# A change to a kernel

A Trainium2 kernel in raw Bass for eight cores. Each change is traced through the code before it is run; then its result is given, and at the end why.

## The inputs

From the reference program:

~~~python
kernel_name = 'mk_xattn_ffn_d2_seqx_r4_f62a4c'
~~~

The reference program's inputs, by name, type and shape, before any split over the cores:

~~~text
x: float32 [8, 256, 256]
ctx_1024: float32 [8, 256, 256]
mask_BxSxS2_bf0: bool [8, 256, 256]
L0_xattn_Wq: float32 [256, 256]
L0_xattn_bq: float32 [256]
L0_xattn_Wk: float32 [256, 256]
L0_xattn_bk: float32 [256]
L0_xattn_Wv: float32 [256, 256]
L0_xattn_bv: float32 [256]
L0_xattn_Wo: float32 [256, 256]
L0_xattn_bo: float32 [256]
L0_xattn_rel_k_table: float32 [33, 16]
L0_xattn_rel_v_table: float32 [33, 16]
L0_ffn_W_router: float32 [256, 4]
L0_ffn_W1: float32 [4, 256, 1024]
L0_ffn_b1: float32 [4, 1024]
L0_ffn_Wo: float32 [1024, 256]
L0_ffn_bo: float32 [256]
L0_ffn_ln_gamma: float32 [256]
L0_ffn_ln_beta: float32 [256]
L1_xattn_Wq: float32 [256, 256]
L1_xattn_Wk: float32 [256, 256]
L1_xattn_Wv: float32 [256, 256]
L1_xattn_Wout: float32 [256, 256]
L1_xattn_b_out: float32 [256]
L1_ffn_weight: float32 [256, 256]
~~~

## The kernel

This version passes the check below. Parts that the changes do not touch are left out, as marked.

~~~python
from contextlib import ExitStack
import numpy as np
import concourse.bass as bass
from concourse import mybir
F32 = mybir.dt.float32
BF16 = mybir.dt.bfloat16
U8 = mybir.dt.uint8
ALU = mybir.AluOpType
ACT = mybir.ActivationFunctionType
AX = mybir.AxisListType
NCORES = 8
P = 128
S, D = 256, 256
H = 16
DK = D // H
H8 = H // 2
T = S // P
C = D // P
E, I = 4, 1024
IC = I // P
R = 16
PARTS = 3
MASKED = 1.0e30
LN_EPS = 1e-5
FFN_EPS = 1e-12
BIT_EPS = 1e-8
ROUND = 1.5 * 2.0 ** 23
ROWS = 32
RG = P // ROWS
G = H // RG
STEPS = ROWS - DK
BAND = 2 * R - 1
JB = 3 * R
WIN = ROWS + JB - 1
MARGIN = R - 1
KPAD = MARGIN + S + 2 * R + 1
SCR = P * (WIN + 1)
PASSES = 4
PAIRS = H // 2
N_PAIRS = PASSES * PAIRS
S_RING, W_RING, WT_RING = 3, 3, 6
TILE = (1, 0)
KEYS = (S, S, S, P)
WARM_UP = 9
SETUP_PACKS = {
# ... lines 46 to 50 left out
CONTEXT_PACKS = {
# ... lines 52 to 54 left out
LATE_PACK = dict(wo0=C * D, wq1=C * D, wo1=C * D, wb=C * D, wr=C * E)
CONSTS = dict(ident=P, mask_q=S, step_k=S, step_v=T * STEPS, tail_mask=JB - BAND, parity=2, firsts=E)
def offsets(pack, at=0):
    out = {}
    for name, n in pack.items():
        out[name] = (at, n)
        at += n
    return out, at
def heads_of(n):
    layer, hp = n // (2 * PAIRS), n % PAIRS
    if layer == 0:
        g = 2 * (hp // RG)
        return (RG * g + hp % RG, RG * (g + 1) + hp % RG)
    return (2 * hp, 2 * hp + 1)
def wt_slot(n):
    return n + n // RG
ON_SCALAR = (0, 3, 4, 9, 10, 12, 15, 16, 17, 18, 21, 22, 23, 24, 25, 28, 29, 30, 31)
SLOTS_ON_SCALAR = {wt_slot(n) for n in ON_SCALAR}
def copies(slot):
    by_scalar = sum(i in SLOTS_ON_SCALAR for i in range(slot + 1))
    return slot + 1 - by_scalar, by_scalar
ORDER_TABLE = """
# ... lines 77 to 114 left out
ORDER = [(step, int(n)) for step, n in (entry.split() for entry in ORDER_TABLE.replace("\n", ",").split(",") if entry.strip())]
NORM_KIND = {"ffn_stats": 1, "ffn_out": 2, "l1_stats": 3, "x3_stats": 4}
NORM_ORDER = [0, 1] + [T * NORM_KIND[step] + t for step, t in ORDER if step in NORM_KIND]
def norm_count(n):
    return NORM_ORDER.index(n) + 1
def _program(nc, x, mask, consts, packs, late, rows_in, b1, w1_in, wf_in, out):
    with ExitStack() as stack:
        def sb(name, shape, dt=F32):
            return stack.enter_context(nc.sbuf_tensor(name, shape, dt))
        def sem(name):
            return stack.enter_context(nc.semaphore(name))
        def dram(name, shape):
            return nc.dram_tensor(name, shape, F32, kind="Internal").ap()
        const_mem = sb("const_mem", [P, sum(CONSTS.values())])
        const_at, _ = offsets(CONSTS)
        def const(name):
            at, n = const_at[name]
            return const_mem[:, at:at + n]
# ... lines 133 to 146 left out
        def setup(name):
            return setup_at[name]
        def chunks(ap, c=C):
            return ap.rearrange("p (c d) -> p c d", c=c)
# ... lines 151 to 154 left out
        def late_w(name):
            at, n = late_at[name]
            return late_mem[:, at:at + n].rearrange("p (c d) -> p c d", c=C)
# ... lines 158 to 178 left out
        band_T = [m.rearrange("p (m q) -> p m q", m=6) for m in (start_mem[:, 0:6 * P], rel1_flat[:, late_at1:late_at1 + 6 * P])]
        fn_T = [chunks(m) for m in (start_mem[:, 6 * P:8 * P], rel1_flat[:, late_at1 + 6 * P:late_at1 + 8 * P])]
        gelu_T = w0_flat[:, 1024:1024 + IC * P].rearrange("p (i s) -> p i s", i=IC)
        q1 = w0_flat[:, 2048:2048 + T * 2 * C * P].rearrange("p (t a o s) -> p t a o s", t=T, a=2, o=C)
        n2_T = chunks(w0_flat[:, 4096:4096 + C * P])
        oh_T = w0_flat[:, 4096 + C * P:4096 + (C + 1) * P].bitcast(BF16).rearrange("p (t s) -> p t s", t=T)
        k0 = sb("k0", [P, RG, G, S])
        k1 = sb("k1", [P, RG, C, S])
        v0 = sb("v0", [P, T, H, ROWS])
        v1 = sb("v1", [P, T, H, ROWS])
        q_plain, XT = chunks(start_mem[:, 0:C * S]), chunks(start_mem[:, C * S:])
        q0 = sb("q0", [P, G, S])
        band = sb("band", [P, T, C, JB, H8])
        sm = sb("sm", [P, S_RING, 2, S])
        wt = sb("wt", [P, WT_RING, T, 2, P])
        wt_flat = wt[:, :, :, :, :].rearrange("p n k i q -> p (n k i q)")
        step_bk = chunks(wt_flat[:, 0:2 * S], 2)
        mx = sb("mx", [P, PASSES, H])
        sums = sb("sums", [P, PASSES, H])
# ... lines 198 to 202 left out
        mask_add = sb("mask_add", [P, T, S])
        def tokens(name):
            return sb(name, [P, T, D])
        X, XN, X1, FN, Y, X2, N2 = [tokens(n) for n in ("X", "XN", "X1", "FN", "Y", "X2", "N2")]
        XB, XG, FB, XB2, X3 = X, X1, FN, X2, Y
        o_ext = [o_ext0[:, :, :], Y[:, :, :].rearrange("p t (g q) -> p (t g) q", q=P)]
        k1_plain = N2
        NORMS = 5 * T
        st6, mv, rs = sb("st6", [P, NORMS, 6]), sb("mv", [P, NORMS, 2]), sb("rs", [P, NORMS])
        oh, lg, lmax = sb("oh", [P, P]), sb("lg", [P, E]), sb("lmax", [P, 2])
        am = sb("am", [P, T, 3])
        a_q, a_qT = start_mem[:, 0:D // 2].bitcast(BF16), chunks(start_mem[:, D // 2:D].bitcast(BF16))
        wsum, wscale = sb("wsum", [P, 2]), sb("wscale", [P, 1])
        ones, minus_half = sb("ones", [P, 1]), sb("minus_half", [P, 1])
        gate = sb("gate", [P, N_PAIRS + NORMS])
        PS = stack.enter_context(nc.psum_tensor("PS", [P, 8, 512], F32))
        PT, PO, SIDE_A, SIDE_B = 3, 5, 6, 7
        XT_BANK, Q_BANK, K0_BANK = (3, 7), ((4, 2), (3, 1)), (0, 4)
        K1_BANK, V1_BANK = 2, 0
        OUT = (SIDE_A, SIDE_B)
        CHAIN_A, CHAIN_B = (SIDE_A, 0), (SIDE_B, 1)
        DOWN, N2T, Q1 = ((2, 0), (SIDE_A, 0)), ((PT, 0), (SIDE_A, C * P)), ((PT + 1, 0), (SIDE_B, 0))
        def bank(n):
            return PS[:, n, :]
        def wait_copied(engine, slot):
            for signal, count in zip(wt_sbuf, copies(slot)):
                if count:
                    engine.wait_ge(signal, count)
        def copy_of(n):
            nk = KEYS[n // PAIRS] // P
            return wt[:, n % WT_RING, 0:nk, :, :], bank(PT + wt_slot(n) % 2).rearrange("p (i k q) -> p k i q", i=2, k=T)[:, 0:nk, :, :]
        def part(at, n):
            return PS[:, at[0], at[1]:at[1] + n]
        e_scr = [dram(f"e_scr{t}", (SCR * H,)) for t in range(T)]
        w_scr = [dram(f"w_scr{t}", (SCR * H,)) for t in range(T)]
        def skewed(scr, first=0, last=JB):
            return bass.AP(scr.tensor, first * H8, [[(WIN + 1) * H8, P], [SCR * H8, C], [1, (last - first) * H8]])
        def window(scr, g, first=0, halves=C):
            return bass.AP(scr.tensor, (first * SCR + ROWS * g * WIN + ROWS * g) * H8, [[WIN * H8, ROWS], [SCR * H8, halves], [1, WIN * H8]])
        x_loaded = [sem(f"x_loaded{u}") for u in range(T)]
# ... lines 243 to 245 left out
        b1_loaded, mask_loaded, w1_loaded, wf_loaded = sem("b1_loaded"), sem("mask_loaded"), sem("w1_loaded"), sem("wf_loaded")
        scr_zeroed, stored = sem("scr_zeroed"), sem("stored")
        band_written = [sem(f"band_written{t}") for t in range(T)]
        rel_loaded = [sem(f"rel_loaded{t}") for t in range(T)]
        w_written = [sem(f"w_written{t}") for t in range(T)]
        band_loaded = [sem(f"band_loaded{t}") for t in range(T)]
        k0_zeroed, k1_zeroed, w0_zeroed, v1_zeroed = [sem(f"k0_zeroed{half}") for half in range(2)], sem("k1_zeroed"), sem("w0_zeroed"), sem("v1_zeroed")
        k1_spread = sem("k1_spread")
        var_ready, rs_ready = sem("var_ready"), sem("rs_ready")
        ones_made = sem("ones_made")
        zeros_made, pool_consts, pool_order, dve_order = sem("zeros_made"), sem("pool_consts"), sem("pool_order"), sem("dve_order")
        xn_ready, xT_psum, xT_sbuf = sem("xn_ready"), sem("xT_psum"), sem("xT_sbuf")
        q1_sbuf = sem("q1_sbuf")
        q_psum, q_sbuf, qr_psum, band_copied, tail_made = sem("q_psum"), sem("q_sbuf"), sem("qr_psum"), sem("band_copied"), sem("tail_made")
        bd_ready, mx_ready, qx_psum, q0_ready = sem("bd_ready"), sem("mx_ready"), sem("qx_psum"), sem("q0_ready")
        k0_ready = [sem(f"k0_ready{half}") for half in range(2)]
        k0_psum, v0_psum, v0_ready = sem("k0_psum"), sem("v0_psum"), sem("v0_ready")
        k1_psum, k1_ready, v1_psum, v1_ready = sem("k1_psum"), sem("k1_ready"), sem("v1_psum"), sem("v1_ready")
        wscale_ready = sem("wscale_ready")
        abs_made, wb_ready, xb_ready, mask_ready = sem("abs_made"), sem("wb_ready"), sem("xb_ready"), sem("mask_ready")
        scores_psum, scored, exped, wt_psum, weighed = [sem(n) for n in ("scores_psum", "scored", "exped", "wt_psum", "weighed")]
# ... lines 267 to 276 left out
        block = stack.enter_context(nc.Block())
        def of_tile(u):
            return slice(TILE[u] * P, (TILE[u] + 1) * P)
        def tile(ap, u):
            return ap[of_tile(u), :]
        @block.sync
        def _(sp):
            def load_pack(n):
                sp.dma_start(pack_at[n], packs[n]).then_inc(pack_loaded[n], 16)
            for u in range(T):
                sp.dma_start(X[:, u, :], tile(x, u)).then_inc(x_loaded[u], 16)
            sp.dma_start(const_mem[:, :], consts).then_inc(const_loaded, 16)
            for n in ("q", "k", "c", "x"):
                load_pack(n)
            sp.dma_start(b1_sb[:, :], b1.rearrange("e (c i) -> (e c) i", i=E * I // P)).then_inc(b1_loaded, 16)
            sp.wait_ge(k0_zeroed[0], 1)
            for u in range(T):
                sp.dma_start(skewed(e_scr[u], JB, WIN + 1), k0[:, 0, 0:2, :]).then_inc(scr_zeroed, 16)
            def windows(u, origin):
                for g in range(RG):
                    k = TILE[u] * P + ROWS * g - origin
                    yield g, slice(ROWS * g, ROWS * (g + 1)), slice(k, k + WIN)
            for u in range(T):
                sp.wait_ge(band_copied, u + 1)
                sp.wait_ge(tail_made, u + 1)
                sp.dma_start(skewed(e_scr[u]), band[:, u, :, :, :].rearrange("p o j h -> p o (j h)")).then_inc(band_written[u], 16)
                sp.wait_ge(zeros_made, u + 1)
                sp.wait_ge(scr_zeroed, 16 * T)
                sp.wait_ge(band_written[u], 16)
                for g, queries, keys in windows(u, 0):
                    sp.dma_start(rel[u][queries, :, keys, :].rearrange("p o k h -> p o (k h)"), window(e_scr[u], g)).then_inc(rel_loaded[u], 16)
            load_pack("v")
            load_pack("r")
            sp.dma_start(late_mem[:, :], late).then_inc(late_loaded, 16)
            for u in range(T):
                sp.dma_start(mask_u8[:, u, :], tile(mask, u)).then_inc(mask_loaded, 16)
            sp.wait_ge(b1_zeroed, 1)
            for i in range(PARTS):
                sp.wait_ge(b1_split, 2 * i + 1)
                sp.dma_start(b1_parts[ROWS * i:ROWS * i + E, :], b1_cut[:, i, :]).then_inc(b1_ready, 16)
            for step, u in ORDER:
                if step == "unload" and u < 2 * T:
                    t, half = u // 2, u % 2
                    sp.wait_ge(exped, RG * (u + 1))
                    for g, queries, keys in windows(t, MARGIN - key0[t]):
                        sp.dma_start(window(w_scr[t], g, half, 1), probs0[t][queries, half:half + 1, keys, :].rearrange("p o k h -> p o (k h)")).then_inc(w_written[t], 16)
                    sp.wait_ge(w_written[t], 16 * RG * (half + 1))
                    sp.dma_start(band[:, t, half, :, :].rearrange("p j h -> p (j h)"),
                                 bass.AP(w_scr[t].tensor, half * SCR * H8, [[(WIN + 1) * H8, P], [1, JB * H8]])).then_inc(band_loaded[t], 16)
                    if u == 2 * T - 1:
                        sp.wait_ge(k1_ready, 1)
                        sp.wait_ge(k1_zeroed, 1)
                        for r in range(RG):
                            own = slice(ROWS * r, ROWS * (r + 1))
                            sp.dma_start(k1[own, r, :, :], k1_plain[own, :, :]).then_inc(k1_spread, 16)
                elif step == "finish":
                    sp.wait_ge(out_ready, u + 1)
                    sp.dma_start(tile(out, u), N2[:, u, :]).then_inc(stored, 16)
            sp.wait_ge(stored, 16 * T)
        @block.gpsimd
        def _(pool):
            Gp = nc.gpsimd
            def deviation(n):
                pool.wait_ge(var_ready, norm_count(n))
                Gp.tensor_tensor(rs[:, n:n + 1], rs[:, n:n + 1], minus_half[:, :], ALU.pow).then_inc(rs_ready, 1)
            Gp.memset(ones[:, :], 1.0).then_inc(ones_made, 1)
            Gp.memset(minus_half[:, :], -0.5).then_inc(ones_made, 1)
            Gp.memset(k0[:, 2:RG, :, :], 0.0).then_inc(k0_zeroed[1], 1)
            Gp.memset(w0[:, :, S:, :], 0.0).then_inc(w0_zeroed, 1)
            pool.wait_ge(ones_made, 2)
            for u in range(T):
                deviation(u)
            Gp.memset(rel0[:, :, :, :], 0.0).then_inc(zeros_made, 1)
            Gp.memset(rel1[:, :, :, :], 0.0).then_inc(zeros_made, 1)
            Gp.memset(v1[:, :, :, :], 0.0).then_inc(v1_zeroed, 1)
            Gp.memset(k1[:, :, :, :], 0.0).then_inc(k1_zeroed, 1)
            pool.wait_ge(const_loaded, 16)
            Gp.tensor_copy(v0[:, :, :, DK:ROWS], step_v.unsqueeze(2).broadcast_to([P, T, H, STEPS])).then_inc(pool_consts, 1)
            Gp.tensor_copy(ident_bf[:, :], ident).then_inc(pool_consts, 1)
            Gp.memset(b1_parts[:, :], 0.0).then_inc(b1_zeroed, 1)
            Gp.memset(oh[:, :], 0.0).then_inc(oh_zeroed, 1)
            pool.wait_ge(b1_loaded, 16)
            for i in range(PARTS):
                Gp.tensor_copy(b1_cut[:, i, :], b1_sb[:, :]).then_inc(b1_split, 1)
                if i + 1 < PARTS:
                    pool.wait_ge(b1_split, 2 * i + 1)
                    Gp.tensor_tensor(b1_sb[:, :], b1_sb[:, :], b1_cut[:, i, :], ALU.subtract).then_inc(b1_split, 1)
                    pool.wait_ge(b1_split, 2 * i + 2)
            pool.wait_ge(pack_loaded["r"], 16)
            Gp.tensor_tensor(dv[:, :, :].rearrange("p a b -> p (a b)"), setup("dv_plus"), setup("dv_minus"), ALU.subtract).then_inc(pool_consts, 1)
            Gp.tensor_tensor(mxv[:, :, :].rearrange("p a b -> p (a b)"), setup("mxv_plus"), setup("mxv_minus"), ALU.subtract).then_inc(pool_consts, 1)
            pool.wait_ge(pool_consts, 4)
            pool.wait_ge(v0_ready, 1)
            pool.wait_ge(k0_ready[1], 2 * RG)
            def load_expert(e):
                pool.dma_start(w1[:, e, :, :], w1_in[e].rearrange("(c p) i -> p c i", p=P)).then_inc(w1_loaded, 16)
            load_expert(0)
            pool.wait_ge(w_written[0], 16 * RG * C)
            pool.dma_start(rows[:, :, :].rearrange("p r d -> p (r d)"), rows_in.partition_broadcast(P)).then_inc(rows_loaded, 16)
            for e in range(1, E):
                load_expert(e)
            pool.wait_ge(rows_loaded, 16)
            pool.wait_ge(xn_ready, T)
            Gp.tensor_tensor(XB[:, :, :], X[:, :, :], rows[:, BO0:BO0 + 1, :].broadcast_to([P, T, D]), ALU.add).then_inc(xb_ready, 1)
            pool.wait_ge(mask_loaded, 16 * T)
            Gp.tensor_scalar(mask_add[:, :, :], mask_u8[:, :, :], MASKED, None, ALU.mult).then_inc(pool_order, 1)
            pool.wait_ge(pool_order, 1)
            for u in range(T):
                Gp.affine_select(out=mask_add[:, u, :], in_=mask_add[:, u, :], compare_op=ALU.is_ge, fill=MASKED,
                                 base=TILE[u] * P, pattern=[[-1, S]], channel_multiplier=1).then_inc(mask_ready, 1)
            def add_row(dst, src, row, t):
                return Gp.tensor_tensor(dst[:, t, :], src[:, t, :], rows[:, row, :], ALU.add)
            for step, t in ORDER:
# ... lines 390 to 399 left out
                elif step == "l1_in":
                    pool.wait_ge(n2_ready, t + 1)
                    add_row(XB2, X2, BO1, t).then_inc(xb2_ready, 1)
        @block.scalar
        def _(act):
            A = nc.scalar
            def copy(dst, src):
                return A.activation(dst, src, ACT.Copy)
            for u in range(T):
                act.wait_ge(xT_psum, u + 1)
                copy(XT[:, :, of_tile(u)], chunks(bank(XT_BANK[u])[:, 0:C * P])).then_inc(xT_sbuf, 1)
            act.wait_ge(pack_loaded["q"], 16)
            for u in range(T):
                act.wait_ge(q_psum, C * u + 1)
                A.activation(q_plain[:, 0, of_tile(u)], bank(Q_BANK[u][0])[:, 0:P], ACT.Identity, bias=setup("bq")[:, 0:1]).then_inc(q_sbuf, 1)
            for t in range(T):
                act.wait_ge(qr_psum, t + 1)
                copy(band[:, t, :, 0:BAND, :], bank(5 + t).rearrange("p (o r h) -> p o r h", o=C, h=H8)[:, :, 0:BAND, :]).then_inc(band_copied, 1)
            for half in range(2):
                act.wait_ge(k0_zeroed[half], 1)
            act.wait_ge(pack_loaded["k"], 16)
            act.wait_ge(k0_psum, 2)
            for r in range(RG):
                own = slice(ROWS * r, ROWS * (r + 1))
                for g in range(2, G):
                    A.activation(k0[own, r, g, :], chunks(bank(K0_BANK[1]))[own, g - 2, :], ACT.Identity, bias=setup("bk")[own, g:g + 1]).then_inc(k0_ready[1], 1)
            for step, n in ORDER:
                if step == "scores":
                    a = n // PAIRS
                    act.wait_ge(scored, n + 1)
                    if n == 0:
                        act.wait_ge(w0_zeroed, 1)
                    if n - W_RING >= T * PAIRS:
                        act.wait_ge(wt_psum, wt_slot(n - W_RING) + 1)
                    for i, h in enumerate(heads_of(n)):
                        nk = KEYS[a]
# ... lines 436 to 439 left out
                elif step == "probs_T" and n in ON_SCALAR:
                    act.wait_ge(wt_psum, wt_slot(n) + 1)
                    if n >= WT_RING:
                        act.wait_ge(weighed, (n - WT_RING) // RG + 1)
                    copy(*copy_of(n)).then_inc(wt_sbuf[1], 1)
                elif step == "keys1":
                    act.wait_ge(k1_psum, 1)
                    copy(k1_plain[:, :, :], chunks(bank(K1_BANK))).then_inc(k1_ready, 1)
                elif step == "values1":
                    act.wait_ge(v1_psum, 1)
                    act.wait_ge(v1_zeroed, 1)
                    for a in range(2):
                        ins = copy(v1[:, :, :, :].rearrange("p k (h a) d -> p k h a d", a=2)[:, :, :, a, a * DK:(a + 1) * DK],
                                   bank(V1_BANK).rearrange("p (k h a d) -> p k h a d", k=T, a=2, d=DK)[:, :, :, a, :])
                    ins.then_inc(v1_ready, 1)
                elif step == "band_T":
                    act.wait_ge(bandT_psum, n + 1)
                    copy(band_T[n][:, 0:4, :], bank(CHAIN_A[n]).rearrange("p (m q) -> p m q", m=4))
                    copy(band_T[n][:, 4:6, :], bank(CHAIN_B[n])[:, 0:2 * P].rearrange("p (m q) -> p m q", m=2)).then_inc(bandT_sbuf, 1)
                elif step == "ffn_in":
                    act.wait_ge(fnT_psum, n + 1)
                    copy(fn_T[n], bank(CHAIN_A[n])[:, 0:C * P].rearrange("p (c s) -> p c s", c=C)).then_inc(fnT_sbuf, 1)
                elif step == "gelu":
                    act.wait_ge(h_psum, (n + 1) * IC // 2)
                    half = n % 2
                    if n >= 2:
                        act.wait_ge(ffn_psum, n - 1)
                    A.activation(gelu_T[:, half * 4:half * 4 + 4, :], bank(SIDE_A + half).rearrange("p (i s) -> p i s", i=4), ACT.Gelu).then_inc(gelu_done, 1)
                elif step == "l1_in":
# ... lines 469 to 471 left out
        def _(dve):
            V = nc.vector
            done = [0]
            def after(ins):
                done[0] += 1
                ins.then_inc(dve_order, 1)
                dve.wait_ge(dve_order, done[0])
            def norm_stats(src, n):
                after(V.bn_stats(st6[:, n, :], src))
                V.memset(gate[:, n:n + 1], 0.0)
                after(V.bn_aggr(mv[:, n, :], st6[:, n, :]))
                V.tensor_scalar(rs[:, n:n + 1], mv[:, n, 1:2], FFN_EPS if n // T == NORM_KIND["ffn_out"] else LN_EPS, None, ALU.add).then_inc(var_ready, 1)
            def normed(dst, src, n):
                dve.wait_ge(rs_ready, norm_count(n))
                return V.tensor_scalar(dst, src, mv[:, n, 0:1], rs[:, n:n + 1], ALU.subtract, ALU.mult)
            V.memset(k0[:, 0:2, :, :], 0.0).then_inc(k0_zeroed[0], 1)
            for u in range(T):
                dve.wait_ge(x_loaded[u], 16)
                norm_stats(X[:, u, :], u)
            for u in range(T):
                normed(XN[:, u, :], X[:, u, :], u).then_inc(xn_ready, 1)
            dve.wait_ge(pack_loaded["q"], 16)
            V.tensor_tensor(setup("bd_plus"), setup("bd_plus"), setup("bd_minus"), ALU.subtract).then_inc(bd_ready, 1)
            for u in range(T):
                dve.wait_ge(q_psum, C * u + 2)
                V.tensor_scalar(q_plain[:, 1, of_tile(u)], bank(Q_BANK[u][1])[:, 0:P], setup("bq")[:, 1:2], None, ALU.add).then_inc(q1_sbuf, 1)
            dve.wait_ge(const_loaded, 16)
            dve.wait_ge(pack_loaded["k"], 16)
            for g in range(2):
                ins = V.tensor_scalar(step_bk[:, g, :], step_k, setup("bk")[:, g:g + 1], None, ALU.add)
            after(ins)
            def clipped(u):
                dve.wait_ge(band_copied, u + 1)
                for o in range(C):
                    last = bank(5 + u).rearrange("p (o r h) -> p o r h", o=C, h=H8)[:, o, BAND:BAND + 1, :]
                    ins = V.tensor_tensor(band[:, u, o, BAND:JB, :], last.broadcast_to([P, JB - BAND, H8]),
                                          tail_mask.unsqueeze(2).broadcast_to([P, JB - BAND, H8]), ALU.mult)
                ins.then_inc(tail_made, 1)
            clipped(0)
            dve.wait_ge(pack_loaded["x"], 16)
            V.tensor_tensor(setup("mx_plus"), setup("mx_plus"), setup("mx_minus"), ALU.subtract).then_inc(mx_ready, 1)
            after(V.tensor_tensor(setup("vrow_a"), setup("vrow_a"), setup("vrow_b"), ALU.add))
            dve.wait_ge(scr_zeroed, 16 * T)
            for half in range(2):
                dve.wait_ge(k0_zeroed[half], 1)
            for half in range(2):
                if half == 0:
                    dve.wait_ge(k0_psum, 1)
                    for r in range(RG):
                        own = slice(ROWS * r, ROWS * (r + 1))
                        V.tensor_tensor(k0[own, r, 0:2, :], chunks(bank(K0_BANK[0]))[own, :, :], step_bk[own, :, :], ALU.add).then_inc(k0_ready[0], 1)
                    clipped(1)
                dve.wait_ge(qx_psum, half + 1)
                V.tensor_tensor(q0[:, 2 * half:2 * half + 2, :], chunks(bank((7, 3)[half])), mask_q.unsqueeze(1).broadcast_to([P, 2, S]), ALU.mult).then_inc(q0_ready, 1)
            def ternary_weight():
                dve.wait_ge(wscale_ready, 1)
                after(V.reciprocal(wsum[:, 1:2], wscale[:, :]))
                after(V.tensor_scalar(wb, wb, wsum[:, 1:2], ROUND, ALU.mult, ALU.add))
                after(V.tensor_scalar(wb, wb, -ROUND, 1.0, ALU.add, ALU.min))
                V.tensor_scalar(wb_bf[:, :, :], wb, -1.0, None, ALU.max).then_inc(wb_ready, 1)
            for step, n in ORDER:
                if step == "scores":
# ... lines 534 to 540 left out
                            dve.wait_ge(mask_ready, T)
                    if n >= S_RING:
                        dve.wait_ge(exped, n - S_RING + 1)
                    V.memset(gate[:, NORMS + n:NORMS + n + 1], 0.0)
                    for i, h in enumerate(heads_of(n)):
                        added = rel[u][:, h // H8, MARGIN:MARGIN + S, h % H8] if a < T else mask_add[:, u, 0:nk]
                        ins = V.tensor_tensor_reduce(out=sm[:, n % S_RING, i, 0:nk], in0=bank(n % S_RING)[:, i * S:i * S + nk], in1=added, scale=1.0,
                                                     scalar=3.0e38, op0=ALU.add, op1=ALU.min, accum_out=mx[:, a, h:h + 1])
                    ins.then_inc(scored, 1)
                elif step == "values0":
                    dve.wait_ge(v0_psum, 1)
                    V.tensor_tensor(v0[:, :, :, 0:DK], bank(5).rearrange("p (k h d) -> p k h d", k=T, d=DK),
                                    setup("vrow_a").rearrange("p (h d) -> p h d", d=DK).unsqueeze(1).broadcast_to([P, T, H, DK]), ALU.add).then_inc(v0_ready, 1)
                elif step == "probs_T" and n not in ON_SCALAR:
                    dve.wait_ge(wt_psum, wt_slot(n) + 1)
                    if n >= WT_RING:
                        dve.wait_ge(weighed, (n - WT_RING) // RG + 1)
                    V.tensor_copy(*copy_of(n)).then_inc(wt_sbuf[0], 1)
                elif step == "sums":
# ... lines 560 to 624 left out
                elif step == "ffn_out":
# ... lines 626 to 631 left out
                    dve.wait_ge(xg_ready, n + 1)
                    V.scalar_tensor_tensor(out=X2[:, n, :], in0=Y[:, n, :], scalar=rs[:, 4 + n:5 + n], in1=XG[:, n, :], op0=ALU.mult, op1=ALU.add).then_inc(x2_ready, 1)
                elif step == "l1_stats":
                    dve.wait_ge(x2_ready, n + 1)
                    norm_stats(X2[:, n, :], 6 + n)
                elif step == "l1_in":
                    if n == 0:
                        dve.wait_ge(k1_spread, 16 * RG)
                    normed(N2[:, n, :], X2[:, n, :], 6 + n).then_inc(n2_ready, 1)
                elif step == "l1_q":
                    dve.wait_ge(q1_psum, n + 1)
                    for a in range(2):
                        ins = V.tensor_scalar(q1[:, n, a, :, :], part(Q1[n], C * P).rearrange("p (o s) -> p o s", o=C), parity[:, a:a + 1], None, ALU.mult)
                    if n == 0:
                        V.tensor_scalar(wscale[:, :], bank(PT + 1)[:, C * P:C * P + 1], 1.0 / (D * D), BIT_EPS, ALU.mult, ALU.add).then_inc(wscale_ready, 1)
                    ins.then_inc(q1_ready, 1)
                    if n == 0:
                        ternary_weight()
                elif step == "out1":
                    dve.wait_ge(y1_psum, n + 1)
                    dve.wait_ge(xb2_ready, n + 1)
                    V.tensor_tensor(X3[:, n, :], bank(OUT[n])[:, 2 * P:4 * P], XB2[:, n, :], ALU.add).then_inc(x3_ready, 1)
                elif step == "x3_stats":
                    dve.wait_ge(x3_ready, n + 1)
# ... lines 656 to 679 left out
        def _(pe):
            TE = nc.tensor
            def accumulate(dst, pairs, **kw):
                for i, (lhsT, rhs) in enumerate(pairs):
                    ins = TE.matmul(dst, lhsT, rhs, start=i == 0, stop=i == len(pairs) - 1, **kw)
                return ins
            def keep_warm(free_bank, products):
                for _ in range(products):
                    TE.matmul(bank(free_bank)[:, 0:P], ones[:, :].broadcast_to([P, P]), ones[:, :].broadcast_to([P, P]), start=True, stop=True)
# ... lines 689 to 702 left out
            def band_scores(u):
                pe.wait_ge(q_sbuf, u + 1)
                pe.wait_ge(q1_sbuf, u + 1)
                for o in range(C):
                    ins = TE.matmul(bank(5 + u)[:, o * D:(o + 1) * D], q_plain[:, o, of_tile(u)], setup("bd_plus"), start=True, stop=True)
                ins.then_inc(qr_psum, 1)
# ... lines 709 to 711 left out
            def keys0(half):
                for gg in range(2):
                    g = 2 * half + gg
                    ins = accumulate(bank(K0_BANK[half])[:, gg * S:(gg + 1) * S], [(wk0[:, c, g * P:(g + 1) * P], ctxT[:, c, :]) for c in range(C)] + [(ident, step_k)] * half)
                ins.then_inc(k0_psum, 1)
# ... lines 717 to 724 left out
            def values(dst, w):
                for kt in range(T):
                    ins = accumulate(dst[:, kt * D:(kt + 1) * D], [(ctxT[:, c, kt * P:(kt + 1) * P], w[:, c, :]) for c in range(C)])
                return ins
            for step, n in ORDER:
                if step == "scores":
                    a = n // PAIRS
                    u, nk = a % T, KEYS[a]
                    if n == 0:
                        pe.wait_ge(q0_ready, 1)
                        pe.wait_ge(k0_ready[0], RG)
                    elif n == RG:
                        pe.wait_ge(q0_ready, 2)
                        pe.wait_ge(k0_ready[1], 2 * RG)
                    elif n == T * PAIRS:
                        pe.wait_ge(k1_spread, 16 * RG)
                        pe.wait_ge(v1_ready, 1)
                    if n % PAIRS == 0 and a >= T:
                        pe.wait_ge(q1_ready, u + 1)
                    if n >= S_RING:
                        pe.wait_ge(scored, n - S_RING + 1)
                    for i, h in enumerate(heads_of(n)):
                        if a < T:
                            q, k = q0[:, h // RG, of_tile(u)], k0[:, h % RG, h // RG, :]
                        else:
                            q, k = q1[:, u, h % 2, h // H8, :], k1[:, h % H8 // 2, h // H8, 0:nk]
                        ins = TE.matmul(bank(n % S_RING)[:, i * S:i * S + nk], q, k, start=True, stop=True)
                    ins.then_inc(scores_psum, 1)
                elif step == "values0":
                    pe.wait_ge(band_copied, 1)
                    pe.wait_ge(tail_made, 1)
                    values(bank(5), wv0).then_inc(v0_psum, 1)
                elif step == "keys1":
                    pe.wait_ge(pack_loaded["v"], 16)
                    pe.wait_ge(scored, T * PAIRS - 1)
                    for o in range(C):
                        ins = accumulate(bank(K1_BANK)[:, o * S:(o + 1) * S], [(wk1[:, c, o * P:(o + 1) * P], ctxT[:, c, :]) for c in range(C)])
                    ins.then_inc(k1_psum, 1)
                elif step == "values1":
                    pe.wait_ge(scored, T * PAIRS)
                    values(bank(V1_BANK), wv1).then_inc(v1_psum, 1)
                elif step == "probs_T":
                    a = n // PAIRS
                    slot = wt_slot(n)
                    pe.wait_ge(exped, n + 1)
                    if slot >= 2:
                        wait_copied(pe, slot - 2)
                    elif slot == 1:
                        pe.wait_ge(k0_ready[1], 2 * RG)
                    for i, h in enumerate(heads_of(n)):
                        for kt in range(KEYS[a] // P):
                            src = probs0[a][:, h // H8, key0[a] + kt * P:key0[a] + (kt + 1) * P, h % H8] if a < T else probs1[:, n % W_RING, i, kt * P:(kt + 1) * P]
                            ins = TE.transpose(bank(PT + slot % 2)[:, (i * T + kt) * P:(i * T + kt + 1) * P], src, ident)
                    ins.then_inc(wt_psum, 1)
                elif step == "weigh":
                    a, half = n // 2, n % 2
                    wait_copied(pe, wt_slot(RG * n + RG - 1))
                    if n == 0:
                        pe.wait_ge(v0_ready, 1)
                        pe.wait_ge(pool_consts, 1)
                    else:
                        pe.wait_ge(unloaded, n)
                    nk = KEYS[a] // P
                    for i in range(2):
                        for kt in range(nk):
                            for r in range(RG):
                                pair = RG * n + r
                                h = heads_of(pair)[i]
                                g = h // RG if a < T else half
                                v = (v0 if a < T else v1)[:, kt, h, :]
                                first, last = kt == 0 and (a < T or i == 0), kt == nk - 1 and (a < T or i == 1)
                                ins = TE.matmul(bank(PO)[ROWS * r:ROWS * (r + 1), g * P:(g + 1) * P], v, wt[:, pair % WT_RING, kt, i, :],
                                                start=first, stop=last, skip_group_check=True)
                    ins.then_inc(weighed, 1)
                elif step == "inverse":
                    slot, half = n * (RG + 1) + RG, n % 2
                    pe.wait_ge(inv_ready, n + 1)
                    wait_copied(pe, slot - 2)
                    TE.transpose(bank(PT + slot % 2)[:, 0:P], inv[:, half * H8:(half + 1) * H8, :].rearrange("p h d -> p (h d)"), ident).then_inc(wt_psum, 1)
                elif step == "band_T":
                    if n == 1:
# ... lines 806 to 885 left out
def image(a):
    return np.ascontiguousarray(a.reshape(-1, P, a.shape[1]).transpose(1, 0, 2).reshape(P, -1))
def constants():
    part, q = np.arange(P), np.arange(S)
    d, b = part % ROWS, part % ROWS - DK
    k = np.arange(S)
    mask_q = np.where(d[:, None] < DK, 1.0, q[None, :] // R == b[:, None])
    step_k = np.where(d[:, None] < DK, 0.0, k[None, :] >= R * b[:, None] + BAND)
    step_v = (np.arange(T)[None, :, None] * P + part[:, None, None]) >= R * np.arange(STEPS)[None, None, :] + BAND
    tail_mask = (part % R)[:, None] + np.arange(BAND, JB)[None, :] < JB - 2
    parity = np.where((part // DK % 2)[:, None] == np.arange(2)[None, :], -DK ** -0.5, 0.0)
    firsts = np.broadcast_to(np.arange(E, 0, -1), (P, E))
    made = dict(ident=np.eye(P), mask_q=mask_q, step_k=step_k, step_v=step_v.reshape(P, -1), tail_mask=tail_mask, parity=parity, firsts=firsts)
    return np.concatenate([made[n] for n in CONSTS], axis=1).astype(np.float32)
def kernel(**inputs):
# ... lines 901 to 904 left out
    last = 2 * R
    def zeros(*shape):
        return np.zeros(shape, np.float32)
# ... lines 908 to 913 left out
        half, r = h // RG, h % RG
# ... lines 915 to 927 left out
    bk = zeros(H, ROWS)
# ... lines 929 to 946 left out
    for core in range(NCORES):
        own = {"x": np.ascontiguousarray(w["x"][core]), "mask": np.ascontiguousarray(w["mask_BxSxS2_bf0"][core])}
# ... lines 949 to 953 left out
    def given(n):
        a = maps[0][f"in_{n}"]
        return nc.dram_tensor(f"in_{n}", a.shape, mybir.dt.from_np(a.dtype), kind="ExternalInput").ap()
    result = nc.dram_tensor("out", (S, D), F32, kind="ExternalOutput").ap()
# ... lines 958 to 962 left out
~~~

## The check

Each version is built for the chip and then run in the instruction-level simulator with its race detector on. The run must end, and the outputs must be finite and agree with the reference within bounds. A version can fail by a data race, a semaphore race, a deadlock, NaN or inf, wrong values, a read of memory that it has not written, or a refusal by the build. The simulator fills memory that was never written with NaN and refuses most reads of bytes that still belong to an earlier tile. The race detector takes semaphore waits and drains, with what follows from them, as order. Queue order serves between TensorE's matmuls and transposes, except in the row-tile case below; on another engine it does not order a compute instruction's write after an earlier compute instruction's read, whatever the distance. It also counts as data races, when nothing orders them, two engines on one PSUM bank and 32-partition quadrant, reads included; two matmuls from different row tiles of one tiling mode into one bank and quadrant; and two Pool instructions in which different Q7 cores both read or both write the same 16 partitions, the cores being counted from each operand's start partition. A wait on an engine's compute instruction covers its earlier compute instructions. Most reads of SBUF or PSUM bytes last written under another tensor's name are refused, padding included.

## Change 1, to the kernel above

~~~diff
--- before.py
+++ after.py
@@ -63,9 +63,18 @@
 def heads_of(n):
     layer, hp = n // (2 * PAIRS), n % PAIRS
     if layer == 0:
-        g = 2 * (hp // RG)
-        return (RG * g + hp % RG, RG * (g + 1) + hp % RG)
-    return (2 * hp, 2 * hp + 1)
+        return (2 * hp, 2 * hp + 1)
+    first = 4 * (hp // 2) + hp % 2
+    return (first, first + 2)
+def row_group(n, h):
+    return h % RG if n < T * PAIRS else h % H8 // 2
+def half_bank(n, i):
+    at = 2 * (n % S_RING) + i
+    return at % S_RING, at // S_RING
+def place_of(layer, half, r, turn):
+    if layer == 0:
+        return 2 * turn + r // 2, r % 2, RG * (2 * half + turn) + r
+    return 2 * (r // 2) + turn, r % 2, H8 * half + 2 * r + turn
 def wt_slot(n):
     return n + n // RG
 ON_SCALAR = (0, 3, 4, 9, 10, 12, 15, 16, 17, 18, 21, 22, 23, 24, 25, 28, 29, 30, 31)
@@ -182,8 +191,8 @@
         q1 = w0_flat[:, 2048:2048 + T * 2 * C * P].rearrange("p (t a o s) -> p t a o s", t=T, a=2, o=C)
         n2_T = chunks(w0_flat[:, 4096:4096 + C * P])
         oh_T = w0_flat[:, 4096 + C * P:4096 + (C + 1) * P].bitcast(BF16).rearrange("p (t s) -> p t s", t=T)
-        k0 = sb("k0", [P, RG, G, S])
-        k1 = sb("k1", [P, RG, C, S])
+        k0 = sb("k0", [P, G, S])
+        k1 = sb("k1", [P, C, S])
         v0 = sb("v0", [P, T, H, ROWS])
         v1 = sb("v1", [P, T, H, ROWS])
         q_plain, XT = chunks(start_mem[:, 0:C * S]), chunks(start_mem[:, C * S:])
@@ -206,7 +215,6 @@
         X, XN, X1, FN, Y, X2, N2 = [tokens(n) for n in ("X", "XN", "X1", "FN", "Y", "X2", "N2")]
         XB, XG, FB, XB2, X3 = X, X1, FN, X2, Y
         o_ext = [o_ext0[:, :, :], Y[:, :, :].rearrange("p t (g q) -> p (t g) q", q=P)]
-        k1_plain = N2
         NORMS = 5 * T
         st6, mv, rs = sb("st6", [P, NORMS, 6]), sb("mv", [P, NORMS, 2]), sb("rs", [P, NORMS])
         oh, lg, lmax = sb("oh", [P, P]), sb("lg", [P, E]), sb("lmax", [P, 2])
@@ -224,6 +232,9 @@
         DOWN, N2T, Q1 = ((2, 0), (SIDE_A, 0)), ((PT, 0), (SIDE_A, C * P)), ((PT + 1, 0), (SIDE_B, 0))
         def bank(n):
             return PS[:, n, :]
+        def scores_at(n, i):
+            b, half = half_bank(n, i)
+            return bank(b)[:, half * S:(half + 1) * S]
         def wait_copied(engine, slot):
             for signal, count in zip(wt_sbuf, copies(slot)):
                 if count:
@@ -249,8 +260,7 @@
         rel_loaded = [sem(f"rel_loaded{t}") for t in range(T)]
         w_written = [sem(f"w_written{t}") for t in range(T)]
         band_loaded = [sem(f"band_loaded{t}") for t in range(T)]
-        k0_zeroed, k1_zeroed, w0_zeroed, v1_zeroed = [sem(f"k0_zeroed{half}") for half in range(2)], sem("k1_zeroed"), sem("w0_zeroed"), sem("v1_zeroed")
-        k1_spread = sem("k1_spread")
+        w0_zeroed, v1_zeroed = sem("w0_zeroed"), sem("v1_zeroed")
         var_ready, rs_ready = sem("var_ready"), sem("rs_ready")
         ones_made = sem("ones_made")
         zeros_made, pool_consts, pool_order, dve_order = sem("zeros_made"), sem("pool_consts"), sem("pool_order"), sem("dve_order")
@@ -289,9 +299,9 @@
             for n in ("q", "k", "c", "x"):
                 load_pack(n)
             sp.dma_start(b1_sb[:, :], b1.rearrange("e (c i) -> (e c) i", i=E * I // P)).then_inc(b1_loaded, 16)
-            sp.wait_ge(k0_zeroed[0], 1)
-            for u in range(T):
-                sp.dma_start(skewed(e_scr[u], JB, WIN + 1), k0[:, 0, 0:2, :]).then_inc(scr_zeroed, 16)
+            sp.wait_ge(v1_zeroed, 1)
+            for u in range(T):
+                sp.dma_start(skewed(e_scr[u], JB, WIN + 1), v1[:, 0, :, :].rearrange("p h d -> p (h d)")).then_inc(scr_zeroed, 16)
             def windows(u, origin):
                 for g in range(RG):
                     k = TILE[u] * P + ROWS * g - origin
@@ -323,12 +333,6 @@
                     sp.wait_ge(w_written[t], 16 * RG * (half + 1))
                     sp.dma_start(band[:, t, half, :, :].rearrange("p j h -> p (j h)"),
                                  bass.AP(w_scr[t].tensor, half * SCR * H8, [[(WIN + 1) * H8, P], [1, JB * H8]])).then_inc(band_loaded[t], 16)
-                    if u == 2 * T - 1:
-                        sp.wait_ge(k1_ready, 1)
-                        sp.wait_ge(k1_zeroed, 1)
-                        for r in range(RG):
-                            own = slice(ROWS * r, ROWS * (r + 1))
-                            sp.dma_start(k1[own, r, :, :], k1_plain[own, :, :]).then_inc(k1_spread, 16)
                 elif step == "finish":
                     sp.wait_ge(out_ready, u + 1)
                     sp.dma_start(tile(out, u), N2[:, u, :]).then_inc(stored, 16)
@@ -341,15 +345,12 @@
                 Gp.tensor_tensor(rs[:, n:n + 1], rs[:, n:n + 1], minus_half[:, :], ALU.pow).then_inc(rs_ready, 1)
             Gp.memset(ones[:, :], 1.0).then_inc(ones_made, 1)
             Gp.memset(minus_half[:, :], -0.5).then_inc(ones_made, 1)
-            Gp.memset(k0[:, 2:RG, :, :], 0.0).then_inc(k0_zeroed[1], 1)
             Gp.memset(w0[:, :, S:, :], 0.0).then_inc(w0_zeroed, 1)
             pool.wait_ge(ones_made, 2)
             for u in range(T):
                 deviation(u)
             Gp.memset(rel0[:, :, :, :], 0.0).then_inc(zeros_made, 1)
             Gp.memset(rel1[:, :, :, :], 0.0).then_inc(zeros_made, 1)
-            Gp.memset(v1[:, :, :, :], 0.0).then_inc(v1_zeroed, 1)
-            Gp.memset(k1[:, :, :, :], 0.0).then_inc(k1_zeroed, 1)
             pool.wait_ge(const_loaded, 16)
             Gp.tensor_copy(v0[:, :, :, DK:ROWS], step_v.unsqueeze(2).broadcast_to([P, T, H, STEPS])).then_inc(pool_consts, 1)
             Gp.tensor_copy(ident_bf[:, :], ident).then_inc(pool_consts, 1)
@@ -367,7 +368,7 @@
             Gp.tensor_tensor(mxv[:, :, :].rearrange("p a b -> p (a b)"), setup("mxv_plus"), setup("mxv_minus"), ALU.subtract).then_inc(pool_consts, 1)
             pool.wait_ge(pool_consts, 4)
             pool.wait_ge(v0_ready, 1)
-            pool.wait_ge(k0_ready[1], 2 * RG)
+            pool.wait_ge(k0_ready[1], 2)
             def load_expert(e):
                 pool.dma_start(w1[:, e, :, :], w1_in[e].rearrange("(c p) i -> p c i", p=P)).then_inc(w1_loaded, 16)
             load_expert(0)
@@ -415,14 +416,10 @@
             for t in range(T):
                 act.wait_ge(qr_psum, t + 1)
                 copy(band[:, t, :, 0:BAND, :], bank(5 + t).rearrange("p (o r h) -> p o r h", o=C, h=H8)[:, :, 0:BAND, :]).then_inc(band_copied, 1)
-            for half in range(2):
-                act.wait_ge(k0_zeroed[half], 1)
             act.wait_ge(pack_loaded["k"], 16)
             act.wait_ge(k0_psum, 2)
-            for r in range(RG):
-                own = slice(ROWS * r, ROWS * (r + 1))
-                for g in range(2, G):
-                    A.activation(k0[own, r, g, :], chunks(bank(K0_BANK[1]))[own, g - 2, :], ACT.Identity, bias=setup("bk")[own, g:g + 1]).then_inc(k0_ready[1], 1)
+            for g in range(2, G):
+                A.activation(k0[:, g, :], chunks(bank(K0_BANK[1]))[:, g - 2, :], ACT.Identity, bias=setup("bk")[:, g:g + 1]).then_inc(k0_ready[1], 1)
             for step, n in ORDER:
                 if step == "scores":
                     a = n // PAIRS
@@ -444,10 +441,10 @@
                     copy(*copy_of(n)).then_inc(wt_sbuf[1], 1)
                 elif step == "keys1":
                     act.wait_ge(k1_psum, 1)
-                    copy(k1_plain[:, :, :], chunks(bank(K1_BANK))).then_inc(k1_ready, 1)
+                    copy(k1[:, :, :], chunks(bank(K1_BANK))).then_inc(k1_ready, 1)
                 elif step == "values1":
                     act.wait_ge(v1_psum, 1)
-                    act.wait_ge(v1_zeroed, 1)
+                    act.wait_ge(scr_zeroed, 16 * T)
                     for a in range(2):
                         ins = copy(v1[:, :, :, :].rearrange("p k (h a) d -> p k h a d", a=2)[:, :, :, a, a * DK:(a + 1) * DK],
                                    bank(V1_BANK).rearrange("p (k h a d) -> p k h a d", k=T, a=2, d=DK)[:, :, :, a, :])
@@ -484,7 +481,7 @@
             def normed(dst, src, n):
                 dve.wait_ge(rs_ready, norm_count(n))
                 return V.tensor_scalar(dst, src, mv[:, n, 0:1], rs[:, n:n + 1], ALU.subtract, ALU.mult)
-            V.memset(k0[:, 0:2, :, :], 0.0).then_inc(k0_zeroed[0], 1)
+            V.memset(v1[:, :, :, :], 0.0).then_inc(v1_zeroed, 1)
             for u in range(T):
                 dve.wait_ge(x_loaded[u], 16)
                 norm_stats(X[:, u, :], u)
@@ -511,15 +508,10 @@
             dve.wait_ge(pack_loaded["x"], 16)
             V.tensor_tensor(setup("mx_plus"), setup("mx_plus"), setup("mx_minus"), ALU.subtract).then_inc(mx_ready, 1)
             after(V.tensor_tensor(setup("vrow_a"), setup("vrow_a"), setup("vrow_b"), ALU.add))
-            dve.wait_ge(scr_zeroed, 16 * T)
-            for half in range(2):
-                dve.wait_ge(k0_zeroed[half], 1)
             for half in range(2):
                 if half == 0:
                     dve.wait_ge(k0_psum, 1)
-                    for r in range(RG):
-                        own = slice(ROWS * r, ROWS * (r + 1))
-                        V.tensor_tensor(k0[own, r, 0:2, :], chunks(bank(K0_BANK[0]))[own, :, :], step_bk[own, :, :], ALU.add).then_inc(k0_ready[0], 1)
+                    V.tensor_tensor(k0[:, 0:2, :], chunks(bank(K0_BANK[0])), step_bk, ALU.add).then_inc(k0_ready[0], 1)
                     clipped(1)
                 dve.wait_ge(qx_psum, half + 1)
                 V.tensor_tensor(q0[:, 2 * half:2 * half + 2, :], chunks(bank((7, 3)[half])), mask_q.unsqueeze(1).broadcast_to([P, 2, S]), ALU.mult).then_inc(q0_ready, 1)
@@ -544,7 +536,7 @@
                     V.memset(gate[:, NORMS + n:NORMS + n + 1], 0.0)
                     for i, h in enumerate(heads_of(n)):
                         added = rel[u][:, h // H8, MARGIN:MARGIN + S, h % H8] if a < T else mask_add[:, u, 0:nk]
-                        ins = V.tensor_tensor_reduce(out=sm[:, n % S_RING, i, 0:nk], in0=bank(n % S_RING)[:, i * S:i * S + nk], in1=added, scale=1.0,
+                        ins = V.tensor_tensor_reduce(out=sm[:, n % S_RING, i, 0:nk], in0=scores_at(n, i)[:, 0:nk], in1=added, scale=1.0,
                                                      scalar=3.0e38, op0=ALU.add, op1=ALU.min, accum_out=mx[:, a, h:h + 1])
                     ins.then_inc(scored, 1)
                 elif step == "values0":
@@ -635,8 +627,6 @@
                     dve.wait_ge(x2_ready, n + 1)
                     norm_stats(X2[:, n, :], 6 + n)
                 elif step == "l1_in":
-                    if n == 0:
-                        dve.wait_ge(k1_spread, 16 * RG)
                     normed(N2[:, n, :], X2[:, n, :], 6 + n).then_inc(n2_ready, 1)
                 elif step == "l1_q":
                     dve.wait_ge(q1_psum, n + 1)
@@ -732,23 +722,24 @@
                     u, nk = a % T, KEYS[a]
                     if n == 0:
                         pe.wait_ge(q0_ready, 1)
-                        pe.wait_ge(k0_ready[0], RG)
+                        pe.wait_ge(k0_ready[0], 1)
                     elif n == RG:
                         pe.wait_ge(q0_ready, 2)
-                        pe.wait_ge(k0_ready[1], 2 * RG)
+                        pe.wait_ge(k0_ready[1], 2)
                     elif n == T * PAIRS:
-                        pe.wait_ge(k1_spread, 16 * RG)
+                        pe.wait_ge(k1_ready, 1)
                         pe.wait_ge(v1_ready, 1)
                     if n % PAIRS == 0 and a >= T:
                         pe.wait_ge(q1_ready, u + 1)
                     if n >= S_RING:
                         pe.wait_ge(scored, n - S_RING + 1)
                     for i, h in enumerate(heads_of(n)):
+                        own = slice(ROWS * row_group(n, h), ROWS * (row_group(n, h) + 1))
                         if a < T:
-                            q, k = q0[:, h // RG, of_tile(u)], k0[:, h % RG, h // RG, :]
+                            q, k = q0[own, h // RG, of_tile(u)], k0[own, h // RG, :]
                         else:
-                            q, k = q1[:, u, h % 2, h // H8, :], k1[:, h % H8 // 2, h // H8, 0:nk]
-                        ins = TE.matmul(bank(n % S_RING)[:, i * S:i * S + nk], q, k, start=True, stop=True)
+                            q, k = q1[own, u, h % 2, h // H8, :], k1[own, h // H8, 0:nk]
+                        ins = TE.matmul(scores_at(n, i)[:, 0:nk], q, k, start=True, stop=True)
                     ins.then_inc(scores_psum, 1)
                 elif step == "values0":
                     pe.wait_ge(band_copied, 1)
@@ -770,7 +761,7 @@
                     if slot >= 2:
                         wait_copied(pe, slot - 2)
                     elif slot == 1:
-                        pe.wait_ge(k0_ready[1], 2 * RG)
+                        pe.wait_ge(k0_ready[1], 2)
                     for i, h in enumerate(heads_of(n)):
                         for kt in range(KEYS[a] // P):
                             src = probs0[a][:, h // H8, key0[a] + kt * P:key0[a] + (kt + 1) * P, h % H8] if a < T else probs1[:, n % W_RING, i, kt * P:(kt + 1) * P]
@@ -785,15 +776,14 @@
                     else:
                         pe.wait_ge(unloaded, n)
                     nk = KEYS[a] // P
-                    for i in range(2):
+                    for turn in range(2):
                         for kt in range(nk):
                             for r in range(RG):
-                                pair = RG * n + r
-                                h = heads_of(pair)[i]
+                                p, i, h = place_of(a // T, half, r, turn)
                                 g = h // RG if a < T else half
                                 v = (v0 if a < T else v1)[:, kt, h, :]
-                                first, last = kt == 0 and (a < T or i == 0), kt == nk - 1 and (a < T or i == 1)
-                                ins = TE.matmul(bank(PO)[ROWS * r:ROWS * (r + 1), g * P:(g + 1) * P], v, wt[:, pair % WT_RING, kt, i, :],
+                                first, last = kt == 0 and (a < T or turn == 0), kt == nk - 1 and (a < T or turn == 1)
+                                ins = TE.matmul(bank(PO)[ROWS * r:ROWS * (r + 1), g * P:(g + 1) * P], v, wt[:, (RG * n + p) % WT_RING, kt, i, :],
                                                 start=first, stop=last, skip_group_check=True)
                     ins.then_inc(weighed, 1)
                 elif step == "inverse":
~~~

### Trace

1. Hunks in diff order.
   - `heads_of` pairs heads (2hp, 2hp+1) in layer 0 and (first, first+2) in layer 1. New helpers: `row_group`, `half_bank`, `place_of`.
   - `k0` becomes [P, G, S], `k1` becomes [P, C, S], and `k1_plain` goes.
   - `scores_at` maps a head of a pair to half of PSUM bank 0, 1 or 2.
   - `k0_zeroed`, `k1_zeroed`, `k1_spread` go, with their waits.
   - The scratch zero source becomes `v1`, which DVE now clears.
   - The k1 spread DMAs and three Pool memsets go.
   - The `k0_ready` counts become 1 (half 0) and 2 (half 1).
   - ScalarE writes `k1` directly and waits on `scr_zeroed` before the v1 copies.
   - Score matmuls contract 32 partitions `own`.
   - `weigh` is reordered through `place_of`.

2. `heads_of` and `place_of`. Layer 0, half 0, turn 0: r=0..3 gives (p,i,h) = (0,0,0), (0,1,1), (1,0,2), (1,1,3), and `heads_of(0)` = (0,1), `heads_of(1)` = (2,3): they agree. Turn 1, half 1, r=3: p=3, i=1, h=15, and pair hp=7 is (14,15). Layer 1, half 0, turn 1, r=2: p=3, i=0, h=5, and hp=3 gives first=4+1=5. Half 1, turn 1, r=3: p=3, i=1, h=15, and hp=7 gives (13,15). Every `wt` slot read matches the head whose probabilities it holds.

3. `weigh` accumulation. In layer 0, `g = h // RG` equals 2*half+turn, so turn 0 and turn 1 use different 128-column ranges, each started at kt=0 and finished before the other starts. In layer 1, g=half, with start at turn 0, kt 0 and the sum continuing through turn 1, for one quadrant per r. On PSUM the Trainium skill says that a first matmul clears bits, not data, over bank and quadrant. The finished columns therefore keep their values, and no open group in a quadrant loses its bits. The order closes this.

4. Row operands. Layer 0 head h lies at rows 32*(h%4) of group h//4, so `q0[own, h // RG, ...]` and `k0[own, h // RG, :]` start at the same partition, one of 0/32/64/96. Layer 1 head h has 16 rows inside row group h%8//2, and `parity` zeroes the partner's rows in `q1`. With the old zero blocks gone, contraction over `own` alone gives the same sum. The operands are legal and the mathematics holds.

5. K producers. DVE writes all of `k0[:, 0:2, :]` in one instruction, count 1. ScalarE runs g=2,3, count 2. The consumers wait 1 and 2. Pool waits `k0_ready[1]` 2, and so does the slot 1 transpose. `k1_ready` reaches 1 from ScalarE and is awaited by PE at n=16. These counts agree.

6. `v1` zero path. DVE clears `v1`, SP waits `v1_zeroed` 1, and two DMAs read `v1[:, 0]`: 16*32=512 elements per partition. The destination columns JB..WIN+1 are (80-48)*8=256 for each of C=2, so 512. The shapes are [128,2,256] against [128,512]. Equal counts are plain from the code; whether the builder wants equal dimensions is not shown, so nothing rests on it. ScalarE's later writes wait `scr_zeroed` 32, which follows the DVE memset as well as the DMA reads. That write after read is ordered.

7. Removed `k1_spread` waits. The wait in DVE's `l1_in` protected N2 from being overwritten while it held `k1_plain`. N2 no longer holds keys, so that reason has gone together with the wait. Other users of N2 lie partly in lines left out.

8. Score banks by hand. `at = 2*(n%3)+i`, bank `at%3`, half `at//3`.
   - n=0: head 0 in bank 0 half 0, head 1 in bank 1 half 0.
   - n=1: head 2 in bank 2 half 0, head 3 in bank 0 half 1.
   - n=2: head 4 in bank 1 half 1, head 5 in bank 2 half 1.
   - n=3: back to bank 0 half 0 and bank 1 half 0.

   Before, pair n owned the whole bank n%3. Now bank 0 is shared by pairs 0 and 1, bank 2 by pairs 1 and 2, and bank 1 by pairs 0 and 2.

9. Does anything order pair 1's write of bank 0 after pair 0's use? PE's only ring wait is `if n >= S_RING: pe.wait_ge(scored, n - S_RING + 1)`. For n=1 and n=2 it does not run. For n=0 the waits are on `q0_ready` and `k0_ready[0]`; n=1 has none in this branch. DVE reads head 0 with `in0=scores_at(n, i)`, bank 0, all 128 partitions, while PE may issue the head 3 matmul into bank 0 half 1. Disjoint columns do not help: the Trainium skill's PSUM page says that two engines on one bank and quadrant collide whatever the address, and that the hardware does not stall.

10. The same pair of accesses between matmuls. Head 0 uses `row_group` 0 and head 3 uses row group 3, both 32-row tiles, both writing 128 output partitions of bank 0. The TensorE page says that matmuls in different row groups run concurrently, and the check takes no queue order across row tiles of one tiling mode that write one bank and quadrant. With nothing between scores 0 and 1 but queue order, this is a second conflict on bank 0.

11. Steady state. At n=3, PE waits `scored` 1, so pair 0 is read, but pair 1 need not be. Head 6 (row group 2) writes bank 0 half 0 while DVE may still read head 3 from bank 0 half 1. At n=18 (layer 1, hp=2, n%3=0) head 4 writes bank 0 after `scored` 16, while pair 16 (n%3=1) holds its second head in bank 0 and needs `scored` 17. The ring wait is one to two pairs short throughout.

12. Could ORDER hide it? The table is left out. A `probs_T` step for pair n waits `exped` n+1, which would order pair n's read before later PE work. To rescue every case, each pair's `probs_T` or an equal wait would have to precede the next pair's scores, which would leave a ring of three with no purpose. The `n >= S_RING` wait is written for pairs running ahead. It remains possible, but the printed lines do not give it.

13. Setup banks 0..2. `keys1` into bank 2 waits `scored` 15. Pair 14 uses banks 1 and 2 and has been read; pair 15 uses 0 and 1. `values1` in bank 0 waits `scored` 16. Pair 16 waits for `k1_ready` and `v1_ready`. These remain sound.

14. Weighing. Head placement, counts and zeroing hold. The fault met first is in the first scores: bank 0 is written by pair 1 while pair 0's matmul from another row tile, or DVE's read, is not ordered before it. A PSUM bank conflict is the forecast; the hidden order and the DMA shape in step 6 are the residual doubts.

Verdict before the run: it fails with a data race (chance of passing: 8 in 100).

### Result

The version failed with a data race.

~~~text
PsumBankConflict: PSUM bank conflict (core 0): PE WRITE(PS) and the earlier PE WRITE(PS) both use PSUM bank 0, partitions 0-31, and nothing orders them: the earlier instruction is PE instruction #40 and engine PE is only synchronized with PE instructions through #31. PSUM collision: two Tensor Engine matmuls from different row tiles (stationary operands at SBUF partitions 0 and 96, tiling mode 32x128) write the same PSUM bank quadrant (partitions 0-127 and 0-127) without ordering. The PE array runs different row tiles of one tiling mode concurrently; on trn2 this is NRT error 1004 (PSUM_COLLISION) at 4 or more fp32 columns per matmul and silently wrong sums at 1-2 columns.
Prior Instruction I-1002 :  PE Matmult wait:S[k0_ready0]>=1 out=[dt.float32@PS_set:[[4096, 128], [1, 256]]] in=[dt.float32@k0_set:[[1024, 32], [1, 256]], dt.float32@q0_set+128:[[1024, 32], [1, 128]]] start_tensor_calc=True stop_tensor_calc=True tile_size=(32, 128) tile_position=(0, 0) 
Current Instruction I-1005 :  PE Matmult out=[dt.float32@PS_set+256:[[4096, 128], [1, 256]]] in=[dt.float32@k0_set+98304:[[1024, 32], [1, 256]], dt.float32@q0_set+98432:[[1024, 32], [1, 128]]] start_tensor_calc=True stop_tensor_calc=True tile_size=(32, 128) tile_position=(96, 0)  update:S[scores_psum]++1
~~~

## Trying a fix

Steps 9 to 11 found this fault. I-1002 is head 0 (partition 0, bank 0, columns 0-255); I-1005 is head 3 of pair 1 (partition 96, `PS_set+256`). `half_bank` makes neighbouring pairs share a bank, while PE waits only for pair n-3.

~~~diff
--- before.py
+++ after.py
@@ -732,7 +732,7 @@
                     if n % PAIRS == 0 and a >= T:
                         pe.wait_ge(q1_ready, u + 1)
-                    if n >= S_RING:
-                        pe.wait_ge(scored, n - S_RING + 1)
                     for i, h in enumerate(heads_of(n)):
+                        if n + i > 1:
+                            pe.wait_ge(scored, n - 1 + i)
                         own = slice(ROWS * row_group(n, h), ROWS * (row_group(n, h) + 1))
                         if a < T:
~~~

The first head's bank was last used by pair n-2, so count n-1 clears it; the second head's bank was used by pair n-1, so count n clears it. Both counts follow DVE's reads and the earlier matmuls. Pair 0 needs no such wait. The closer waits could deadlock if the left-out ORDER relied on a longer lead, though every engine walks the same list. Faults in left-out users of the moved heads remain possible. Chance of passing: 76 in 100.

The patched version passed the check.

The pass confirms that the waits on `scored` order the reported matmuls, and with them the DVE reads; it was not run on a chip. It is a cure that keeps the 32-row products. The forecast's deadlock over left-out ORDER did not come. The cause's "PE waits only for pair n-3" is false for pairs 1 and 2, where no ring wait ran. Given up is overlap: a pair's second head now waits for DVE to finish the previous pair.

## Why change 1 failed

The rule comes from the message and the Trainium skill's PSUM page: different row tiles of one tiling mode may not write one bank and quadrant at the same time, and software must order them.

The unchanged kernel contracted all 128 partitions, with zeros in the other row groups, and gave pair n the whole bank `n % S_RING`, which was reused only after `scored` counted pair n-3.

A chip would be harmed: the page measures error 1004 at four or more columns, and these matmuls write 256.

The trace in hindsight. Step 10 decided it, naming the very pair reported. Step 9 named a DVE read against the same PE write; the message does not report it, and the patched version orders it too, because each wait on `scored` follows that read.

Step 11 holds, and its "throughout" can be checked on two more pairs. At n=4, bank 2 also holds a head of pair 2 and bank 0 a head of pair 3, but the wait is for `scored` 2. At n=5, bank 1 also holds a head of pair 3 and bank 2 a head of pair 4, but the wait is for `scored` 3.

Step 12 left open what the left-out ORDER gives; the result settles that it gives no order between pairs 0 and 1. The pass settles step 6's shape doubt.

To carry over. When matmuls use different row tiles, as when a full-height matmul is cut to 32 rows, list for each PSUM bank and 32-partition quadrant the row tiles that write it, and the semaphore wait or drain that orders them. Neither disjoint columns nor queue order separates different row tiles of one tiling mode there.
